# A change to a kernel

A Trainium2 kernel in raw Bass. Each change is traced through the code before it is run; then its result is given, and at the end why.

## The inputs

From the reference program:

~~~python
kernel_name = 'mk_prb_d2_jaxref_r8_2f1d19'
~~~

The reference program's inputs, by name, type and shape:

~~~text
L0_attn_x: float32 [8, 512, 128]
L0_attn_Wq: float32 [128, 128]
L0_attn_bq: float32 [128]
L0_attn_Wk: float32 [2, 128, 128]
L0_attn_bk: float32 [2, 128]
L0_attn_Wv: float32 [2, 128, 128]
L0_attn_bv: float32 [2, 128]
L0_attn_Wo: float32 [128, 128]
L0_attn_bo: float32 [128]
L0_attn_ln_g: float32 [128]
L0_attn_ln_b: float32 [128]
L0_ffn_router_w: float32 [8, 128]
L0_ffn_router_b: float32 [8]
L0_ffn_expert_w: float32 [8, 128, 128]
L0_ffn_expert_b: float32 [8, 128]
L1_attn_wq: float32 [128, 128]
L1_attn_wk: float32 [128, 128]
L1_attn_wv: float32 [128, 128]
L1_attn_wgq: float32 [128, 64]
L1_attn_wgk: float32 [128, 64]
L1_attn_wgv: float32 [128, 64]
L1_attn_r_out_w: float32 [64, 128]
L1_attn_gate_local_w: float32 [16, 8]
L1_attn_gate_remote_w: float32 [16, 8]
L1_attn_w_out: float32 [128, 128]
L1_ffn_gate_w: float32 [8, 128]
L1_ffn_w1: float32 [8, 128, 512]
L1_ffn_b1: float32 [8, 512]
L1_ffn_w2: float32 [8, 512, 128]
L1_ffn_b2: float32 [8, 128]
~~~

## The kernel

This version passes the check below. Parts that the changes do not touch are left out, as marked.

~~~python
from contextlib import ExitStack
import concourse.bass as bass
from concourse import mybir
F32 = mybir.dt.float32
BF16 = mybir.dt.bfloat16
I32 = mybir.dt.int32
ALU = mybir.AluOpType
ACT = mybir.ActivationFunctionType
AX = mybir.AxisListType.X
P = 128
EPS = 1e-5
NEG = -1e30
# ... lines 13 to 15 left out
        self.eng, self.sem, self.n = eng, sem, 0
# ... lines 17 to 28 left out
def build(nc, d, out, sorted0, sorted1, ydram):
    B, S, C = d["L0_attn_x"].shape
    E = d["L0_ffn_router_w"].shape[0]
    F = d["L1_ffn_w1"].shape[2]
# ... lines 33 to 35 left out
    T = S // P
    NT = B * T
    FC = F // P
    ROW = C + 2
    NT0 = sorted0.shape[0] // P
    NT1 = sorted1.shape[0] // P
    NT1U = NT1 - 1
# ... lines 43 to 54 left out
    with ctx:
        def sb(name, shape, dt=F32):
            return ctx.enter_context(nc.sbuf_tensor(name, shape, dt))
        def sem(name):
            return ctx.enter_context(nc.semaphore(name))
        x_all = sb("x_all", [P, NT, C])
        xr_all = sb("xr_all", [P, NT, ROW])
        xnT_all = sb("xnT_all", [C, B * (W + S)])
        w2 = sb("w2", [P, E * FC, C])
        b1T = sb("b1T", [P, E * FC])
# ... lines 65 to 71 stand in the diff
        lower = sb("lower", [P, P], BF16)
        block1 = sb("block1", [P, H])
# ... lines 74 to 90 left out
        ones_row = sb("ones_row", [1, P])[:, :]
        bv_bc = sb("bv_bc", [P, NK, C])
        rb_bc = sb("rb_bc", [P, E])
# ... lines 94 to 102 stand in the diff
        wgq = sb("wgq", [C, 2 * LAT])
        wgk = sb("wgk", [C, 2 * LAT])
        wgv = sb("wgv", [C, LAT])
        rout = sb("rout", [2 * LAT, 2, C])
        wout = sb("wout", [C, C])
# ... lines 108 to 126 left out
        kidx = sb("kidx", [P, NT1])
        cmp_ = sb("cmp_", [P, NT1 * E])
# ... lines 129 to 131 left out
        kexp = sb("kexp", [P, NT1])
        expert = sb("expert", [P, 2, NT1], I32)
# ... lines 134 to 139 left out
        SPACE = 20620
        arena = sb("arena", [P, SPACE + E * F])
        w1 = arena[:, SPACE:SPACE + E * F].rearrange("p (e f) -> p e f", e=E)
# ... lines 143 to 145 left out
        def view(n, parts=P, dt=F32):
            a = arena[0:parts, at[0]:at[0] + n]
            at[0] += n
            assert at[0] <= limit[0], at[0]
            return a if dt == F32 else a.bitcast(dt)
        psum = ctx.enter_context(nc.psum_tensor("psum", [P, 8, 512], F32))
# ... lines 152 to 154 left out
        s_w3 = sem("s_w3")
        s_const = sem("s_const")
        s_pool = sem("s_pool")
        s_pre = [sem(f"s_pre{n}") for n in range(2)]
        s_chain = sem("s_chain")
        s_achain = sem("s_achain")
# ... lines 161 to 166 stand in the diff
        s_xn = sem("s_xn")
        s_tp = sem("s_tp")
# ... lines 169 to 191 left out
        start_views()
        raw = view(6 * C).rearrange("p (n c) -> p n c", n=6)
# ... lines 194 to 202 stand in the diff
                eng.dma_start(dst, src).then_inc(sem_, 16)
        def x_loads(sp):
            for b in range(B):
                sp.dma_start(x_all[:, b * T:(b + 1) * T, :], x_v[:, b * T:(b + 1) * T, :]).then_inc(s_x[b], 16)
        def setup_loads(act):
            load_list(act, s_w, [
# ... lines 209 to 214 left out
                (raw_e, d["L0_ffn_expert_w"].rearrange("e o c -> o e c")),
                (raw_b, d["L1_ffn_b1"].rearrange("e (j f) -> (e j) f", f=P)),
# ... lines 217 to 227 stand in the diff
            load_list(sp, s_w2, [
                (glr[:, 0, :], d["L1_attn_gate_local_w"].rearrange("h e -> (h e)").partition_broadcast(P)),
                (glr[:, 1, :], d["L1_attn_gate_remote_w"].rearrange("h e -> (h e)").partition_broadcast(P)),
# ... lines 231 to 233 left out
                (wgq[:, 0:LAT], d["L1_attn_wgq"]),
                (wgk[:, 0:LAT], d["L1_attn_wgk"]),
# ... lines 236 to 255 stand in the diff
            ch.after(g.memset(onesb[:, :], 1.0))
            ch.after(g.memset(b3[:, :], 0.0))
            ch.after(g.memset(ones_row, 1.0))
            ch.after(g.memset(xnT_all[:, :].rearrange("p (b n) -> p b n", b=B)[:, :, 0:W], 0.0))
            ch.after(g.memset(pre_row, 0.0))
# ... lines 261 to 276 left out
            ch.after(g.iota(kidx[:, :], pattern=[[1, NT1]], base=0, channel_multiplier=0,
                            allow_small_or_imprecise_dtypes=True))
            ch.sync()
            def keep(view, pattern, base, mult, fill=0.0, op=ALU.is_ge):
                ch.link(g.affine_select(out=view, in_=view, compare_op=op, fill=fill, base=base, pattern=pattern,
                                        channel_multiplier=mult))
            keep(ident[:, :], [[-1, P]], 0, 1, 1.0, ALU.not_equal)
            ch.link(g.iota(pre_row[:, C + 1:C + 2].bitcast(I32), pattern=[[0, 1]], base=BAD_ROW,
# ... lines 285 to 301 left out
            ch.link(g.tensor_tensor(tmp, ident[:, 0:64], ident[:, 64:P], ALU.add))
            ch.link(g.tensor_tensor(tmp[:, 0:32], tmp[:, 0:32], tmp[:, 32:64], ALU.add))
            ch.link(g.tensor_tensor(tmp[:, 0:16], tmp[:, 0:16], tmp[:, 16:32], ALU.add))
# ... lines 305 to 310 stand in the diff
                pe.transpose(psum[:, 3, i * C:(i + 1) * C], raw[:, i, :], ident[:, :])
            pe.transpose(psum[:, 2, 0:C], raw[:, 4, :], ident[:, :])
            pe.transpose(psum[:, 4, C:2 * C], raw[:, 5, :], ident[:, :])
            for i in range(2):
                pe.transpose(psum[:, 4, 2 * C + i * E:2 * C + (i + 1) * E], raw_r[:, i, :], ident[0:E, 0:E])
            mm = pe.transpose(psum[:, 4, 3 * C:3 * C + E * FC], raw_b, ident[0:E * FC, 0:E * FC])
            mm.then_inc(s_tr, 1)
            for e in range(E):
                mm = pe.transpose(psum[:, 5 + e // 4, (e % 4) * C:(e % 4 + 1) * C], raw_e[:, e, :], ident[:, :])
            mm.then_inc(s_tr, 1)
        def setup_pe_bias(pe):
            pe.wait_ge(s_seta, 2)
            pe.wait_ge(s_setv, 4)
            pe.matmul(psum[0:1, 2, C:2 * C], lnb[:, :], woT[:, :], start=True, stop=False)
            pe.matmul(psum[0:1, 2, C:2 * C], ones_row[:, 0:1], bo_row[:, :], start=False, stop=True).then_inc(s_tr, 1)
        def setup_act(act):
            act.wait_ge(s_w, 16 * N_W)
# ... lines 328 to 334 left out
            act.activation(weT, psum[:, 5:7, :].rearrange("p a (b c) -> p (a b) c", c=C), ACT.Copy).then_inc(s_seta, 1)
        N_SETA = 5
        def setup_dve(v):
            v.wait_ge(s_tr, 1)
            v.tensor_tensor(wqT[:, :], psum[:, 3, 0:C], ident[:, :], ALU.add).then_inc(s_setv, 1)
            v.tensor_tensor(wkT.rearrange("p (k c) -> p k c", k=NK),
                            psum[:, 3, C:3 * C].rearrange("p (k c) -> p k c", k=NK),
                            ident[:, :].unsqueeze(1).to_broadcast([P, NK, C]), ALU.add).then_inc(s_setv, 1)
            v.tensor_tensor(wvT[:, 0, :], psum[:, 3, 3 * C:4 * C], ident[:, :], ALU.add).then_inc(s_setv, 1)
# ... lines 344 to 370 stand in the diff
            v.wait_ge(s_const, 3)
            ch.link(v.tensor_reduce(head_m[:, :], block1[:, :].rearrange("p (g h) -> p h g", g=G), AX, ALU.add))
            ch.after(v.tensor_scalar(head_m[:, :], head_m[:, :], SCORE, None, ALU.mult))
            ch.after(v.tensor_scalar(gk_m[:, :], block1[0:64, :], SCORE, None, ALU.mult))
            ch.after(v.tensor_scalar(wgk[:, 0:LAT], wgk[:, 0:LAT], NL / S, None, ALU.mult))
            ch.after(v.tensor_scalar(wgv[:, :], wgv[:, :], NL / S, None, ALU.mult))
            ch.after(v.tensor_scalar(wout[:, :], wout[:, :], 0.5, None, ALU.mult))
            ch.link(v.tensor_tensor(glr[:, :, :], glr[:, :, :], wq1[:, :].unsqueeze(1).to_broadcast([C, 2, C]),
                                    ALU.mult))
# ... lines 380 to 382 left out
            v.engine_nop().then_inc(s_l1, 1)
# ... lines 384 to 392 left out
        s_yl = [sem(f"s_yl{r}") for r in range(4)]
        s_yu = sem("s_yu")
        s_rn = sem("s_rn")
        NP2 = B // 2
        def flat(a, n):
            return a[:, n:n + 1, :].rearrange("p a c -> p (a c)")
        def variances(v, ch, i):
# ... lines 400 to 402 left out
            ch.after(v.tensor_tensor(rs, me, mo, ALU.subtract))
            ch.link(v.tensor_tensor(q, qe, qo, ALU.add))
            ch.link(v.tensor_tensor(rs, rs, rs, ALU.mult))
            ch.link(v.scalar_tensor_tensor(out=rs, in0=rs, scalar=C / 4.0, in1=q, op0=ALU.mult, op1=ALU.add))
            v.tensor_scalar(rs, rs, 1.0 / C, EPS, ALU.mult, ALU.add).then_inc(s_stat, 1)
        def inverses(v, ch, i):
            m, rs = (a[:, i * 2 * T:(i + 1) * 2 * T] for a in (mean, rstd))
            ch.link(v.reciprocal(rs, rs))
            ch.link(v.scalar_tensor_tensor(out=m, in0=m, scalar=-0.5, in1=rs, op0=ALU.mult, op1=ALU.mult))
# ... lines 412 to 460 left out
        def root(act, layer, i):
            rs = rstd[:, i * 2 * T:(i + 1) * 2 * T]
            act.wait_ge(s_stat, i + (NP2 * layer + 1))
# ... lines 464 to 476 left out
        def gather_pool(g, p):
            for b in (2 * p, 2 * p + 1):
                if p >= 2:
                    g.wait_ge(s_yu, 2 * (p - 1))
                for t in range(T):
                    g.indirect_dma_start(out=yl[b % 4][:, t, :], out_offset=None, in_=ydram[0:NT0 * P, :],
                                         in_offset=bass.IndirectOffsetOnAxis(ap=slot[:, 0, b * T + t:b * T + t + 1],
                                                                             axis=0),
                                         bounds_check=NT0 * P - 1, oob_is_err=False).then_inc(s_yl[b % 4], 16)
        def norm1_statistics(v, ch, i):
            for b in (2 * i, 2 * i + 1):
                v.wait_ge(s_yl[b % 4], 64 * (i // 2 + 1))
# ... lines 489 to 499 left out
        def norm1_inverses(v, ch, i):
            v.wait_ge(s_root, NP2 + i + 1)
            inverses(v, ch, i)
            v.engine_nop().then_inc(s_rn, 1)
# ... lines 504 to 519 left out
        def route_first(v, ch):
            ch.link(v.tensor_reduce(top[:, :], lg[:, :, :], AX, ALU.max))
            ch.link(v.tensor_tensor(ra[:, :, :], lg[:, :, :], bc_e(top[:, :]), ALU.subtract))
            v.engine_nop().then_inc(s_rt, 1)
# ... lines 524 to 529 left out
        def route_mask(v, ch, layer):
# ... lines 531 to 534 left out
            v.engine_nop().then_inc(s_rt, 1)
# ... lines 536 to 555 left out
        def route_slots(v, ch, layer):
            nt = NT1 if layer else NT0
            c3 = cmp_[:, 0:E * NT].rearrange("p (e t) -> p e t", e=E)
            ch.link(v.tensor_tensor(c3, cnt[:, :].unsqueeze(2).to_broadcast([P, E, NT]),
                                    big_t[:, :].unsqueeze(1).to_broadcast([P, E, NT]), ALU.is_gt))
# ... lines 561 to 569 left out
            ch.link(v.tensor_tensor(dst2[:, :], src2[:, :], cnt[:, :], ALU.subtract))
            ch.link(v.tensor_scalar(dst2[:, :], dst2[:, :], float(P), None, ALU.mult))
            ch.link(v.tensor_tensor(rd[:, :, :], rd[:, :, :], dst2[:, :].unsqueeze(1).to_broadcast([P, NT, E]),
                                    ALU.add))
            for c, m in ((0, m1), (1, m2))[:layer + 1]:
                ch.link(v.tensor_tensor(rc[:, :, :], rd[:, :, :], m[:, :, :], ALU.mult))
                ch.link(v.tensor_reduce(slotf[:, :], rc[:, :, :], AX, ALU.add))
                ch.link(v.tensor_copy(slot[:, c, :], slotf[:, :]))
            v.engine_nop().then_inc(s_slot, 1)
            c4 = cmp_[:, 0:nt * E].rearrange("p (k e) -> p k e", e=E)
            ch.link(v.tensor_tensor(c4, kidx[:, 0:nt].unsqueeze(2).to_broadcast([P, nt, E]),
                                    src2[:, :].unsqueeze(1).to_broadcast([P, nt, E]), ALU.is_ge))
            ch.link(v.tensor_reduce(kexp[:, 0:nt], c4, AX, ALU.add))
            ch.link(v.tensor_scalar(expert[:, layer, 0:nt], kexp[:, 0:nt], float(E - 1), None, ALU.min))
            v.engine_nop().then_inc(s_exp, 1)
        def routing0_dve(v):
# ... lines 586 to 593 left out
            v.engine_nop().then_inc(s_rt, 1)
# ... lines 595 to 599 left out
        def routing0_pe(pe):
            pe.wait_ge(s_rt, 2)
            m = mb[:, :, :].rearrange("p t e -> p (t e)")
            pe.matmul(psum[:, 6, 0:NT * E], lower[:, :], m, start=True, stop=True)
            pe.matmul(psum[:, 7, 0:NT * E], onesb[:, 0:P], m, start=True, stop=True).then_inc(s_rps, 1)
        def scatter_pool(g, layer, choice, dst):
            g.wait_ge(s_slot, layer + 1)
            g.wait_ge(s_xn, B * (layer + 1))
# ... lines 608 to 616 stand in the diff
        NKN = T * NK * H
        NQN = T * H
# ... lines 619 to 626 left out
        a_uq = [view(S) for _ in range(2)]
        a_tk = [view(2 * S) for _ in range(2)]
        a_sq = [view(S) for _ in range(2)]
# ... lines 630 to 632 left out
        a_kh = [view(2 * S).rearrange("p (t k c) -> p t k c", t=T, k=NK) for _ in range(2)]
# ... lines 634 to 639 left out
        g_y = [view(4 * C).rearrange("p (j c) -> p j c", j=4) for _ in range(2)]
        g_xT = [view(4 * P) for _ in range(2)]
        g_x = [view(4 * C).rearrange("p (j c) -> p j c", j=4) for _ in range(3)]
        a_o = [view(S).rearrange("p (t c) -> p t c", t=T) for _ in range(2)]
        yl = [view(T * C).rearrange("p (t c) -> p t c", t=T) for _ in range(4)]
# ... lines 645 to 648 left out
        (a_q, a_tqr, a_uqr, a_zqr, a_sqr, a_nsq, a_nsu, a_k, a_tkr, a_ukr, a_k2r, a_red, a_root, b_all) = (
            sem(n) for n in ("a_q a_tqr a_uqr a_zqr a_sqr a_nsq a_nsu a_k a_tkr a_ukr a_k2r a_red a_root "
# ... lines 651 to 672 left out
        def group_turn_pe(pe, k):
# ... lines 674 to 676 left out
            for j in range(4):
                mm = pe.transpose(psum[:, 1, j * P:(j + 1) * P], g_x[k % 3][:, j, :], ident[:, :])
            mm.then_inc(g_xTp, 1)
        def group_turn_act(act, k):
# ... lines 681 to 683 left out
            act.activation(g_xT[k % 2], psum[:, 1, :], ACT.Copy).then_inc(g_xTr, 1)
        def group_pe(pe, k):
            if k:
                pe.wait_ge(g_yr, k)
# ... lines 688 to 699 stand in the diff
            if k >= 2:
                act.wait_ge(g_st[k % 2], 16 * (k // 2))
            act.activation(g_y[k % 2].rearrange("p j c -> p (j c)"), psum[:, 3, :], ACT.Copy).then_inc(g_yr, 1)
        def feat_pe(pe, prev, cur):
            if cur:
                b, r = batch(cur), cur[0] % 2
                pe.wait_ge(a_uqr, b + 1)
                pe.matmul(psum[:, r, :], b3[:, 0:C], onesb[:, :], start=True, stop=False)
                pe.matmul(psum[:, r, :], wqT[:, :], xnT(b), start=False, stop=True).then_inc(a_q, 1)
                pe.wait_ge(a_ukr, b + 1)
                for t in range(T):
                    o = psum[:, 2 + 2 * r + t // 2, (t % 2) * 2 * C:(t % 2 + 1) * 2 * C]
# ... lines 712 to 721 stand in the diff
                for t in range(T):
                    mm = pe.matmul(psum[:, 6 + r, t * H:(t + 1) * H], a_sq[r][:, t * P:(t + 1) * P],
# ... lines 724 to 727 left out
        def feat_act(act, prev, cur):
            if cur:
                b, r = batch(cur), cur[0] % 2
                act.wait_ge(a_q, b + 1)
                act.wait_ge(a_zqr, b + 1)
                act.activation(a_uq[r], psum[:, r, :], ACT.Tanh, scale=0.5).then_inc(a_tqr, 1)
                act.wait_ge(a_k, b + 1)
                act.wait_ge(a_ukr, b + 1)
                act.activation(a_tk[r], keys_psum(r), ACT.Tanh, scale=0.5).then_inc(a_tkr, 1)
            if prev:
                b = batch(prev)
                act.wait_ge(a_ukr, b + 3)
                act.wait_ge(a_red, b + 1)
                act.activation(a_k2, a_uk[:, bass.ds(b * 2 * S, 2 * S)], ACT.Square, bias=1.0).then_inc(a_k2r, 1)
# ... lines 742 to 746 left out
        def feat_dve(v, prev, cur):
            if cur:
                b, r = batch(cur), cur[0] % 2
                v.wait_ge(a_tqr, b + 1)
                v.scalar_tensor_tensor(out=a_uq[r], in0=a_uq[r], scalar=1.0, in1=psum[:, r, :], op0=ALU.add,
                                       op1=ALU.mult).then_inc(a_uqr, 1)
                v.wait_ge(a_uqr, b + 3)
                v.tensor_scalar(a_zqs[:, bass.ds(b * S, S)], a_uq[r], 1.0, None, ALU.add).then_inc(a_zqr, 1)
                v.wait_ge(a_tkr, b + 1)
                v.scalar_tensor_tensor(out=a_uk[:, bass.ds(b * 2 * S, 2 * S)], in0=a_tk[r], scalar=1.0,
                                       in1=keys_psum(r), op0=ALU.add, op1=ALU.mult).then_inc(a_ukr, 1)
            if prev:
                b, r = batch(prev), prev[0] % 2
                v.wait_ge(a_k2r, b + 1)
                v.tensor_reduce(a_nn[:, bass.ds(b * NN, NKN)], a_k2.rearrange("p (n e) -> p n e", e=HD), AX,
                                ALU.add).then_inc(a_red, 1)
                v.wait_ge(a_nsq, b + 2)
                v.tensor_copy(a_nn[:, bass.ds(b * NN + NKN, NQN)], psum[:, 6 + r, 0:NQN]).then_inc(a_nsu, 1)
        def roots_act(act):
            act.wait_ge(a_red, 1 + B)
            act.wait_ge(a_nsu, 2 + B)
            act.activation(a_nn, a_nn, ACT.Sqrt).then_inc(a_root, 1)
        def roots_dve(v):
# ... lines 770 to 772 left out
            v.wait_ge(a_zqr, 2 + B)
            v.wait_ge(a_sqr, B)
            v.sem_inc(b_all, 1)
        def state_pe(pe, three, two, one, turn, work):
            if two:
                b, r = batch(two), two[0] % 2
                pe.wait_ge(b_gs, b + 1)
                for k in range(NK):
                    mm = pe.transpose(psum[:, 2, k * C:(k + 1) * C], a_G[:, k, 0:C], ident[:, :])
# ... lines 782 to 791 left out
            if three:
                b = batch(three)
                pe.wait_ge(b_on, b + 1)
                for t in range(T):
                    mm = pe.transpose(psum[:, 6, t * P:(t + 1) * P], a_on[:, t, :], ident[:, :])
# ... lines 797 to 808 left out
                group_turn_pe(pe, k)
            if three:
# ... lines 811 to 817 stand in the diff
                                   start=False, stop=(t == T - 1), skip_group_check=True)
                mm.then_inc(b_wo, 1)
            if one:
                b, r = batch(one), one[0] % 2
                pe.wait_ge(b_kh, b + 1)
                for k in range(NK):
                    for t in range(T):
                        mm = pe.matmul(psum[:, 0, k * NG:(k + 1) * NG], a_kh[r][:, t, k, :],
                                       xr_all[:, bass.ds(b * T + t, 1), 0:NG].rearrange("p a c -> p (a c)"),
# ... lines 827 to 860 left out
        def state_dve(v, three, two, one):
            ch = Chain(v, s_chain)
            if three:
                v.wait_ge(b_sq, batch(three) + 1)
                ch.link(v.reciprocal(a_rl[:, :], a_ve[:, :]))
                v.scalar_tensor_tensor(out=a_nb[:, :], in0=mv4[:, :, 0], scalar=-1.0, in1=a_rl[:, :], op0=ALU.mult,
                                       op1=ALU.mult).then_inc(b_rl, 1)
# ... lines 868 to 872 left out
            if two:
# ... lines 874 to 882 left out
                v.tensor_tensor(a_bd, a_s[:, 0, :], bmask[:, :, :].rearrange("p h e -> p (h e)"),
                                ALU.mult).then_inc(b_bd, 1)
# ... lines 885 to 887 left out
            if one:
                b, r = batch(one), one[0] % 2
                v.scalar_tensor_tensor(out=a_kh[r].rearrange("p t k (h e) -> p (t k h) e", e=HD),
                                       in0=a_uk[:, bass.ds(b * 2 * S, 2 * S)].rearrange("p (n e) -> p n e", e=HD),
                                       scalar=1.0, in1=a_kn[:, :].unsqueeze(2).to_broadcast([P, NKN, HD]),
                                       op0=ALU.add, op1=ALU.mult).then_inc(b_kh, 1)
# ... lines 894 to 954 left out
        def ffn_sp(sp):
            sv = sorted1.rearrange("(n p) c -> p n c", p=P)
            def step(k, i, r):
                t = tile(k, i, r, -2)
                if t:
# ... lines 960 to 964 left out
                    sp.dma_start(f_w1[rr % 4], w1[:, bass.ds(e, 1), :].rearrange("p a f -> p (a f)")).then_inc(
                        f_w[rr % 4], 16)
                t = tile(k, i, r, 0)
                if t:
# ... lines 969 to 974 left out
                    sp.dma_start(f_x[rr], sv[:, bass.ds(n, 1), :].rearrange("p a c -> p (a c)")).then_inc(
                        f_ld[rr], 16)
            steps(sp, 0, 2, step)
        def ffn_pe(pe):
            def step(k, i, r):
                t = tile(k, i, r, 1)
                if t:
                    n, u, rr = t
                    pe.wait_ge(f_ld[rr], (u + 1) * 16)
                    pe.transpose(psum[:, rr % 2, 0:P], f_x[rr][:, 0:C], ident[:, :]).then_inc(f_xTp, 1)
# ... lines 985 to 1044 left out
        def ffn_pool(g):
            def step(k, i, r):
                t = tile(k, i, r, 0)
                if t:
# ... lines 1049 to 1053 left out
                    g.indirect_dma_start(out=ydram, out_offset=bass.IndirectOffsetOnAxis(
# ... lines 1055 to 1061 left out
        c_kz = [view(G * XP).rearrange("p (h n) -> p h n", h=G) for _ in range(2)]
        c_gq = [view(S) for _ in range(2)]
        c_gk = [view(LH * NL).rearrange("p (n h) -> p n h", h=LH) for _ in range(2)]
        c_gv = [view(G * LH * (HD + 1)).rearrange("p (j h e) -> p j h e", j=G, h=LH) for _ in range(2)]
        c_lg = view(S)
        c_lsx = [view(512) for _ in range(2)]
        c_sx = [view(512) for _ in range(2)]
        c_p = [view(512) for _ in range(2)]
        c_pp = [view(512) for _ in range(2)]
        c_pc = [view(512) for _ in range(2)]
        c_lp = [view(512) for _ in range(2)]
        c_lpT = [view(512) for _ in range(2)]
# ... lines 1074 to 1076 left out
        c_t = [view(T * 2 * H).rearrange("p (a n) -> p a n", a=2) for _ in range(2)]
# ... lines 1078 to 1081 left out
        c_v = [view((NB + 1) * G * HE).rearrange("p (n g h e) -> p n g h e", n=NB + 1, g=G, h=G) for _ in range(2)]
        c_q = [mix0[:, k * S:(k + 1) * S] for k in range(2)]
        c_xp8 = wkv[:, :]
        c_cb, c_cbT = mix0[:, 2 * S:3 * S], mix0[:, 3 * S:4 * S]
# ... lines 1086 to 1091 left out
        def ring_uses():
            seq = list(first)
            for b in range(B):
                for half, names in enumerate((even, odd)):
                    for n in names:
                        owner = b + (n[0] == "+") - (n[0] == "-")
                        if 0 <= owner < B:
                            seq.append((n.lstrip("+-"), owner))
                    seq += behind.get((b, half), [])
            seq += [(n, B - 1) for n in ("remT", "remo", "cbT", "out")]
            return {use: k for k, use in enumerate(seq)}
# ... lines 1103 to 1108 stand in the diff
            k = uses_of[name, b]
            return psum[:, 4 + k % 4, :], r_rdy[k % 4], r_free[k % 4], k // 4 + 1
# ... lines 1111 to 1114 left out
        def emptied(eng, name, b):
            _, _, free, n = slot_of(name, b)
            eng.wait_ge(free, n)
        def attn1_init(g, r):
            ch = Chain(g, s_pool)
            g.sem_clear(s_pool)
# ... lines 1121 to 1134 left out
            ch.after(g.tensor_copy(c_v[r].rearrange("p n g h e -> p (n g) h e")[:, :, :, HD],
                                   quad[:, :].unsqueeze(1).to_broadcast([P, (NB + 1) * G, G])))
            ch.link(g.tensor_copy(c_gv[r][:, :, :, HD:HD + 1],
                                  gm[:, :].unsqueeze(1).unsqueeze(3).to_broadcast([P, G, LH, 1])))
            g.engine_nop().then_inc(c_init, 1)
        def attn1_pe(pe):
# ... lines 1141 to 1145 left out
            def rows_turned(b):
                pe.wait_ge(s_xn, B + b + 1)
                o, rdy = begin("xT", b)
                for t in range(T):
                    mm = pe.transpose(o[:, t * P:(t + 1) * P], xr_all[:, b * T + t, 0:C], ident[:, :])
                mm.then_inc(rdy, 1)
            def logits(i):
                emptied(pe, "xT", 2 * i + 1)
                o, rdy = begin("lg", i)
                for t in range(2 * T):
                    mm = pe.matmul(o[:, t * E:(t + 1) * E], xnT(2 * i + t // T, t % T * P, (t % T + 1) * P),
                                   rwT[:, 1, :], start=True, stop=True, skip_group_check=True)
# ... lines 1158 to 1162 left out
            def routing1():
# ... lines 1164 to 1167 left out
                pe.matmul(o[:, NT * E:2 * NT * E], onesb[:, 0:P], m, start=True, stop=True).then_inc(rdy, 1)
            def project(name, b):
# ... lines 1170 to 1180 left out
                elif name == "G":
                    for n in range(NB):
                        k, t = n % G, n // G
                        og = o[W * k:W * k + W, 0:T * 2 * H].rearrange("p (a t h) -> p a t h", a=2, t=T)
                        mm = pe.matmul(og[:, :, t, :], xnT(b, n * W, (n + 1) * W),
                                       wg16[:, :, :].rearrange("p a h -> p (a h)"), start=True, stop=True,
                                       skip_group_check=True)
                elif name == "GX":
# ... lines 1189 to 1192 left out
                    mm = pe.matmul(o[:, G * LAT:G * LAT + NL], wgk[:, :], c_xp, start=True, stop=True,
                                   skip_group_check=True)
# ... lines 1195 to 1198 left out
            def scores(u):
# ... lines 1200 to 1204 left out
                if u:
                    pe.wait_ge(c_sxr, 2 * u)
                for tt in range(2):
                    for k in range(G):
# ... lines 1209 to 1214 left out
                        if n == 0:
                            for g in range(G):
                                row = slice(W * g, W * g + W)
                                o = psum[0:W, g, 0:256].rearrange("p (h c m) -> p h c m", h=G, c=2)
                                mm = pe.matmul(o[:, :, 0, :], eye32[row, :], negs[row, :], start=False, stop=True,
                                               skip_group_check=True)
# ... lines 1221 to 1334 left out
        def attn1_act(act):
# ... lines 1336 to 1370 left out
            def pooled_rows(b):
                if b < B:
                    act.wait_ge(c_xpr, 2 * b + 1)
                    act.activation(c_xp8.rearrange("p (n h) -> p n h", h=LH),
                                   c_xp.unsqueeze(2).to_broadcast([C, NL, LH]), ACT.Copy).then_inc(c_xpr, 1)
# ... lines 1376 to 1379 left out
            def probs(b, t):
# ... lines 1381 to 1383 left out
                act.wait_ge(c_sxr, j + 1)
# ... lines 1385 to 1461 left out
                    logits(2)
# ... lines 1463 to 1468 stand in the diff
                    v.tensor_reduce(c_xp, xnT(b).rearrange("p (n e) -> p n e", n=NL), AX, ALU.add).then_inc(c_xpr, 1)
            def latent_operands(b):
                if b < B:
                    o, free = filled(v, "GX", b)
                    v.tensor_tensor(c_gk[b % 2][0:LAT, :, :],
                                    o[0:LAT, G * LAT:G * LAT + NL].unsqueeze(2).to_broadcast([LAT, NL, LH]),
                                    gk_m[:, 0:LH].unsqueeze(1).to_broadcast([LAT, NL, LH]), ALU.mult)
                    v.tensor_tensor(c_gv[b % 2][:, :, :, 0:HD],
                                    o[:, 0:G * LAT].rearrange("p (j h e) -> p j h e", j=G, h=LH),
                                    gm[:, :].unsqueeze(1).unsqueeze(3).to_broadcast([P, G, LH, HD]),
                                    ALU.mult).then_inc(free, 1)
            def window_softmax(u):
# ... lines 1481 to 1483 left out
                for tt in range(2):
# ... lines 1485 to 1487 left out
                    ch.link(v.copy_predicated(cur, later[:, :].bitcast(I32).unsqueeze(1).unsqueeze(1)
                                              .to_broadcast([P, G, G, W]), sv[:, :, :, 0, :]))
# ... lines 1490 to 1492 left out
                        v.wait_ge(c_pr, j - 1)
# ... lines 1494 to 1499 stand in the diff
                sv = o[:, 0:n * LH].rearrange("p (n h) -> p n h", h=LH)
# ... lines 1501 to 1504 left out
                v.tensor_tensor(c_lsx[t % 2][:, 0:n * LH].rearrange("p (n h) -> p n h", h=LH), sv,
                                c_lmx.unsqueeze(1).to_broadcast([P, n, LH]), ALU.subtract).then_inc(free, 1)
                v.wait_ge(free, slot_of(f"L{t}", b)[3])
            def split(b, t):
                o, free = filled(v, f"T{t}", b)
                ov = o.rearrange("p (g q) -> p g q", g=G)
                for part, m in ((c_pp, m_prev), (c_pc, m_cur)):
                    ins = v.tensor_tensor(part[t % 2].rearrange("p (g q) -> p g q", g=G), ov,
                                          m[:, :, :].rearrange("p k q -> p (k q)").unsqueeze(1).to_broadcast([P, G, P]),
                                          ALU.mult)
                ins.then_inc(free, 1)
            def normalise(b, s):
# ... lines 1517 to 1523 left out
                ch.link(v.scalar_tensor_tensor(out=c_rs, in0=gl, scalar=1.0, in1=c_rs,
                                               op0=ALU.add, op1=ALU.mult))
                v.tensor_tensor(c_lg[:, 2 * s * C:2 * (s + 1) * C].rearrange("p (n e) -> p n e", e=HD), ov[:, :, 0:HD],
                                c_rs.unsqueeze(2).to_broadcast([P, 2 * H, HD]), ALU.mult)
                v.tensor_tensor(c_rem[:, 2 * s * LAT:2 * (s + 1) * LAT].rearrange("p (n e) -> p n e", e=HD),
                                lv[:, :, 0:HD], c_lrs.unsqueeze(2).to_broadcast([P, 2 * LH, HD]),
                                ALU.mult).then_inc(free, 1)
                v.wait_ge(free, slot_of(f"O{s}", b)[3])
            def joined(b):
# ... lines 1533 to 1535 left out
                v.scalar_tensor_tensor(out=c_cb.rearrange("p (n e) -> p n e", e=HD),
                                       in0=c_t[b % 2][:, 1, :].unsqueeze(2).to_broadcast([P, T * H, HD]), scalar=1.0,
                                       in1=o.rearrange("p (n e) -> p n e", e=HD), op0=ALU.add,
                                       op1=ALU.mult).then_inc(free, 1)
# ... lines 1540 to 1549 left out
            latent_operands(0)
            window_softmax(0)
# ... lines 1552 to 1560 stand in the diff
                    norm1_statistics(v, ch, 3)
                if b == 2:
# ... lines 1563 to 1567 left out
                if b == 0:
                    norm1_inverses(v, ch, 1)
# ... lines 1570 to 1580 stand in the diff
                if b == 1:
                    for i in range(NP2):
# ... lines 1583 to 1590 left out
                    route_mask(v, ch, 1)
                normalise(b, 1)
# ... lines 1593 to 1598 stand in the diff
        s_ids = sem("s_ids")
        def ids1(g):
# ... lines 1601 to 1606 left out
        z_y = [view(2 * S).rearrange("p (k t c) -> p k t c", k=2, t=T) for _ in range(Z)]
# ... lines 1608 to 1625 left out
        def last_act(act):
            with act.Fori(0, B // Z) as i:
                for r in range(Z):
                    b = i * Z + r
                    act.wait_ge(z_ld[r], (i + 1) * 32)
                    for t in range(T):
                        ins = act.activation(z_y[r][:, 0, t, :], z_y[r][:, 0, t, :], ACT.Copy,
                                             scale=gate[:, 0, bass.ds(b * T + t, 1)])
                    ins.then_inc(z_s, 1)
        def last_dve(v):
            ch = Chain(v, s_chain)
            with v.Fori(0, B // Z) as i:
                for r in range(Z):
                    b = i * Z + r
                    v.wait_ge(z_ld[r], (i + 1) * 32)
                    for t in range(T):
                        n = b * T + t
                        xt = x_all[:, bass.ds(n, 1), :].rearrange("p a c -> p (a c)")
                        ch.after(v.scalar_tensor_tensor(out=xt, in0=z_y[r][:, 1, t, :],
                                                        scalar=gate[:, 1, bass.ds(n, 1)], in1=xt,
                                                        op0=ALU.mult, op1=ALU.add))
# ... lines 1647 to 1649 left out
                    xb = x_all[:, bass.ds(b * T, T), :]
# ... lines 1651 to 1654 left out
        def _(sp):
            x_loads(sp)
            late_loads(sp)
            groups_sp(sp)
            expert_loads(sp)
# ... lines 1660 to 1666 stand in the diff
        def _(g):
            setup_pool(g)
# ... lines 1669 to 1678 left out
            scatter_pool(g, 1, 0, sorted1)
            ids1(g)
            scatter_pool(g, 1, 1, sorted1)
            ffn_pool(g)
        @block.scalar
        def _(act):
# ... lines 1685 to 1700 left out
        def _(v):
            for s, n in [(a_uqr, 2), (a_zqr, 2), (a_ukr, 2),
                         (a_nsu, 2), (a_nsq, 1), (a_red, 1), (b_xu, 1)]:
# ... lines 1704 to 1712 left out
            norm1_statistics(v, ch, 0)
            norm1_inverses(v, ch, 0)
# ... lines 1715 to 1721 stand in the diff
        def _(pe):
# ... lines 1723 to 1725 left out
            setup_pe_bias(pe)
# ... lines 1727 to 1743 stand in the diff
        "L0_ffn_expert_w", "L0_ffn_expert_b", "L1_attn_wq", "L1_attn_wk", "L1_attn_wv", "L1_attn_wgq",
        "L1_attn_wgk", "L1_attn_wgv", "L1_attn_r_out_w", "L1_attn_gate_local_w", "L1_attn_gate_remote_w",
        "L1_attn_w_out", "L1_ffn_gate_w", "L1_ffn_w1", "L1_ffn_b1", "L1_ffn_w2", "L1_ffn_b2"]
def kernel(**inputs):
# ... lines 1748 to 1761 left out
    sorted1 = nc.dram_tensor("sorted1", (2 * rows + experts * P, shape[2] + 2), F32, kind="Internal").ap()
    ydram = nc.dram_tensor("ydram", (2 * rows, shape[2]), F32, kind="Internal").ap()
    build(nc, d, out, sorted0, sorted1, ydram)
    r = run_bass_kernel_spmd(nc, [arrays], core_ids=[0])
    return r.results[0]["out_0_dram"]
~~~

## The check

Each version is built for the chip and then run in the instruction-level simulator with its race detector on. The run must end, and the outputs must be finite and agree with the reference within bounds. A version can fail by a data race, a semaphore race, a deadlock, NaN or inf, wrong values, a read of memory that it has not written, or a refusal by the build. The simulator fills memory that was never written with NaN and refuses most reads of bytes that still belong to an earlier tile.

## Change 1, to the kernel above

~~~diff
--- before.py
+++ after.py
@@ -65,7 +65,6 @@
         b2_bc = sb("b2_bc", [P, E, C])
         mix0 = sb("mix0", [P, 2 * E * C])
         weT = mix0[:, 0:E * C].rearrange("p (e c) -> p e c", e=E)
-        eb_row = mix0[0:1, E * C:2 * E * C]
         pre_row = sb("pre_row", [P, ROW])[:, :]
         ident = sb("ident", [P, P])
         onesb = sb("onesb", [P, 512], BF16)
@@ -94,9 +93,14 @@
         lng = sb("lng", [C, 1])
         lnb = sb("lnb", [C, 1])
         bo_row = sb("bo_row", [1, C])
-        bo_all = sb("bo_all", [1, C])
-        bparts = sb("bparts", [3, 3, 3 * C], BF16)
-        b3 = sb("b3", [P, 3 * C], BF16)
+        spare = mix0[0:1, E * C:2 * E * C]
+        bo_all, bo_res = spare[:, 0:C], spare[:, C:2 * C]
+        bo_parts = spare[:, 2 * C:4 * C].bitcast(BF16).rearrange("o (k c) -> o k c", c=C)
+        BJ = 16
+        BP = (3 + E) * C // BJ
+        bias_all = sb("bias_all", [BP, 2, BJ])
+        bias_parts = sb("bias_parts", [BP, 3, BJ], BF16)
+        b3 = sb("b3", [P, (4 + E) * C], BF16)
         wq1 = sb("wq1", [C, C])
         wk1 = sb("wk1", [C, C])
         wv1 = sb("wv1", [C, C])
@@ -161,6 +165,8 @@
         s_tr = sem("s_tr")
         s_trc = sem("s_trc")
         s_bp = sem("s_bp")
+        s_b3 = sem("s_b3")
+        s_bo = sem("s_bo")
         s_setv = sem("s_setv")
         s_seta = sem("s_seta")
         s_phase = sem("s_phase")
@@ -194,9 +200,7 @@
         raw_e = view(E * C).rearrange("p (n c) -> p n c", n=E)
         raw_r = view(2 * C, parts=E).rearrange("p (n c) -> p n c", n=2)
         raw_b = view(P, parts=E * FC)
-        brow = view(3 * C, parts=3)
-        bres = view(3 * C, parts=3)
-        N_W = 15
+        N_W = 16
         GM_TMP = at[0]
         def load_list(eng, sem_, pairs):
             for dst, src in pairs:
@@ -217,11 +221,12 @@
                 (lng[:, :], d["L0_attn_ln_g"].rearrange("(c o) -> c o", o=1)),
                 (lnb[:, :], d["L0_attn_ln_b"].rearrange("(c o) -> c o", o=1)),
                 (bo_row[:, :], d["L0_attn_bo"].rearrange("(o c) -> o c", o=1)),
-                (brow[:, 0:C], d["L0_attn_bq"].partition_broadcast(3)),
-                (brow[:, C:3 * C], d["L0_attn_bk"].rearrange("k c -> (k c)").partition_broadcast(3)),
+                (bias_all[0:C // BJ, 0, :], d["L0_attn_bq"].rearrange("(p j) -> p j", j=BJ)),
+                (bias_all[C // BJ:3 * C // BJ, 0, :], d["L0_attn_bk"].rearrange("k (p j) -> (k p) j", j=BJ)),
+                (bias_all[3 * C // BJ:BP, 0, :], d["L0_ffn_expert_b"].rearrange("e (p j) -> (e p) j", j=BJ)),
                 (bv_bc[:, :, :], d["L0_attn_bv"].partition_broadcast(P)),
                 (rb_bc[:, :], d["L0_ffn_router_b"].partition_broadcast(P))])
-        N_W2 = 12
+        N_W2 = 11
         def late_loads(sp):
             sp.wait_ge(s_const, 2)
             sp.dma_start(s0_v, pre_row[:, 0:C].unsqueeze(1).to_broadcast([P, NT0, C])).then_inc(s_pre[0], 16)
@@ -236,20 +241,26 @@
                 (wgv[:, :], d["L1_attn_wgv"]),
                 (rout[0:LAT, 0, :], d["L1_attn_r_out_w"]),
                 (rout[LAT:2 * LAT, 1, :], d["L1_attn_r_out_w"]),
-                (wout[:, :], d["L1_attn_w_out"]),
-                (eb_row, d["L0_ffn_expert_b"].rearrange("(o e) c -> o (e c)", o=1))])
-        def expert_loads(sp):
-            for p in range(NP2):
-                for r in range(2):
-                    sp.wait_ge(s_yl[2 * (p % 2) + r], 64 * (p // 2 + 1))
-            v = sorted1.rearrange("(n p) c -> p n c", p=P)
-            sp.dma_start(v, pre_row.unsqueeze(1).to_broadcast([P, NT1, ROW])).then_inc(s_pre[1], 16)
+                (wout[:, :], d["L1_attn_w_out"])])
+            sp.wait_ge(s_bp, 5)
+            for k in range(3):
+                sp.dma_start(b3[k:k + 1, 0:(3 + E) * C].rearrange("o (p j) -> o p j", j=BJ),
+                             bias_parts[:, k, :]).then_inc(s_b3, 16)
             load_list(sp, s_w3, [
                 (w2[:, :, :], d["L1_ffn_w2"].rearrange("e (j f) h -> f (e j) h", f=P)),
                 (b2_bc[:, :, :], d["L1_ffn_b2"].partition_broadcast(P))])
+            v = sorted1.rearrange("(n p) c -> p n c", p=P)
+            sp.dma_start(v, pre_row.unsqueeze(1).to_broadcast([P, NT1, ROW])).then_inc(s_pre[1], 16)
+            sp.wait_ge(s_bp, 10)
+            for k in range(3):
+                sp.dma_start(b3[k:k + 1, (3 + E) * C:(4 + E) * C], bo_parts[:, k, :]).then_inc(s_bo, 16)
+        def expert_loads(sp):
             sp.wait_ge(s_yu, 2 * NP2)
             sp.wait_ge(s_phase, 3)
-            sp.dma_start(w1, d["L1_ffn_w1"].rearrange("e h f -> h e f")).then_inc(s_w3, 16)
+            for e in range(E):
+                sp.wait_ge(c_sxr, 12 + 6 * e)
+                sp.dma_start(w1[:, e, :], d["L1_ffn_w1"][e]).then_inc(s_w3, 16)
+        N_W3 = 2 + E
         def setup_pool(g):
             ch = Chain(g, s_pool)
             ch.after(g.memset(ident[:, :], 0.0))
@@ -305,6 +316,9 @@
             ch.link(g.tensor_tensor(gm[:, :], tmp[:, 0:8], tmp[:, 8:16], ALU.add))
             g.engine_nop().then_inc(s_const, 1)
         def setup_pe(pe):
+            pe.wait_ge(s_pool, 2)
+            for _ in range(28):
+                pe.matmul(psum[:, 0, :], onesb[:, 0:P], onesb[:, :], start=True, stop=True)
             pe.wait_ge(s_const, 2)
             pe.wait_ge(s_w, 16 * N_W)
             for i in range(4):
@@ -344,27 +358,24 @@
             v.tensor_tensor(wvT[:, 1, :], psum[:, 2, 0:C], ident[:, :], ALU.add).then_inc(s_setv, 1)
         def setup_dve_bias(v):
             v.wait_ge(s_tr, 3)
-            v.tensor_copy(bo_all[:, :], psum[0:1, 2, C:2 * C]).then_inc(s_setv, 1)
+            v.tensor_copy(bo_all, psum[0:1, 2, C:2 * C]).then_inc(s_setv, 1)
         N_SETV = 5
         def biases_pool(g):
             g.wait_ge(s_w, 16 * N_W)
-            g.tensor_copy(bparts[:, 0, :], brow).then_inc(s_bp, 1)
-            g.wait_ge(s_bp, 1)
-            g.tensor_tensor(bres, brow, bparts[:, 0, :], ALU.subtract).then_inc(s_bp, 1)
-            g.wait_ge(s_bp, 2)
-            g.tensor_copy(bparts[:, 1, :], bres).then_inc(s_bp, 1)
-            g.wait_ge(s_bp, 3)
-            g.tensor_tensor(bres, bres, bparts[:, 1, :], ALU.subtract).then_inc(s_bp, 1)
-            g.wait_ge(s_bp, 4)
-            g.tensor_copy(bparts[:, 2, :], bres).then_inc(s_bp, 1)
-            g.wait_ge(s_bp, 5)
-            for k in range(3):
-                g.tensor_scalar(bparts[:, k, :], bparts[:, k, :], ident[0:3, k:k + 1], None, ALU.mult).then_inc(s_bp, 1)
-            g.wait_ge(s_bp, 8)
-            g.tensor_tensor(bparts[:, 0, :], bparts[:, 0, :], bparts[:, 1, :], ALU.add).then_inc(s_bp, 1)
-            g.wait_ge(s_bp, 9)
-            g.tensor_tensor(b3[0:3, :], bparts[:, 0, :], bparts[:, 2, :], ALU.add).then_inc(s_bp, 1)
-        N_BP = 10
+            split_pool(g, bias_all[:, 0, :], bias_all[:, 1, :], bias_parts, 0)
+            g.wait_ge(s_setv, N_SETV)
+            split_pool(g, bo_all, bo_res, bo_parts, 5)
+        def split_pool(g, whole, rest, parts, n):
+            g.tensor_copy(parts[:, 0, :], whole).then_inc(s_bp, 1)
+            g.wait_ge(s_bp, n + 1)
+            g.tensor_tensor(rest, whole, parts[:, 0, :], ALU.subtract).then_inc(s_bp, 1)
+            g.wait_ge(s_bp, n + 2)
+            g.tensor_copy(parts[:, 1, :], rest).then_inc(s_bp, 1)
+            g.wait_ge(s_bp, n + 3)
+            g.tensor_tensor(rest, rest, parts[:, 1, :], ALU.subtract).then_inc(s_bp, 1)
+            g.wait_ge(s_bp, n + 4)
+            g.tensor_copy(parts[:, 2, :], rest).then_inc(s_bp, 1)
+            g.wait_ge(s_bp, n + 5)
         def layer1_dve(v):
             ch = Chain(v, s_chain)
             v.wait_ge(s_w2, 16 * N_W2)
@@ -608,9 +619,16 @@
             g.wait_ge(s_pre[layer], 16)
             for t in range(NT):
                 if layer:
-                    g.wait_ge(c_sxr, 12 + (choice * NT + t) * 20 // (2 * NT))
-                else:
-                    g.wait_ge(a_zqr, 2 + t // 3 if t < 3 * B else 2 + B)
+                    g.wait_ge(c_pace, 42 + choice * NT + t)
+                elif t >= 3 * B:
+                    g.wait_ge(a_zqr, 2 + B)
+                elif t >= 3:
+                    if t % 3 == 0:
+                        g.wait_ge(a_zqr, 2 + t // 3)
+                    elif t % 3 == 1:
+                        g.wait_ge(a_ukr, 2 + t // 3)
+                    else:
+                        g.wait_ge(a_nsu, 1 + t // 3)
                 g.indirect_dma_start(out=dst, out_offset=bass.IndirectOffsetOnAxis(ap=slot[:, choice, t:t + 1], axis=0),
                                      in_=xr_all[:, t, :] if layer else xr_all[:, t, 0:C], in_offset=None, bounds_check=dst.shape[0] - 1,
                                      oob_is_err=False).then_inc(s_sc, 16)
@@ -688,12 +706,16 @@
             else:
                 pe.wait_ge(s_exp, 1)
             pe.wait_ge(g_xTr, k + 1)
+            chosen = []
             for j in range(4):
                 e = pe.value_load(expert[0:1, 0, 4 * k + j:4 * k + j + 1], min_val=0, max_val=E - 1)
-                o = psum[:, 3, j * C:(j + 1) * C]
-                pe.matmul(o, ones_row, eb_row[:, bass.ds(e * C, C)], start=True, stop=False)
-                mm = pe.matmul(o, g_xT[k % 2][:, j * P:(j + 1) * P],
-                               weT[:, bass.ds(e, 1), :].rearrange("p a c -> p (a c)"), start=False, stop=True)
+                pe.matmul(psum[:, 3, j * C:(j + 1) * C], onesb[:, 0:P], b3[:, bass.ds(e * C + 3 * C, C)],
+                          start=(j == 0), stop=False, skip_group_check=True)
+                chosen.append(e)
+            for j, e in enumerate(chosen):
+                mm = pe.matmul(psum[:, 3, j * C:(j + 1) * C], g_xT[k % 2][:, j * P:(j + 1) * P],
+                               weT[:, bass.ds(e, 1), :].rearrange("p a c -> p (a c)"), start=False, stop=True,
+                               skip_group_check=True)
             mm.then_inc(g_yp, 1)
         def group_act(act, k):
             act.wait_ge(g_yp, k + 1)
@@ -712,10 +734,11 @@
                     pe.matmul(o, onesb[:, 0:P], b3[:, C:3 * C], start=True, stop=False)
                     mm = pe.matmul(o, xnT(b, t * P, (t + 1) * P), wkT, start=False, stop=True)
                 mm.then_inc(a_k, 1)
+                if b == 0:
+                    routing0_pe(pe)
             if prev:
                 b, r = batch(prev), prev[0] % 2
                 if b == 0:
-                    routing0_pe(pe)
                     pe.wait_ge(s_rt, 3)
                 pe.wait_ge(a_sqr, b + 1)
                 pe.wait_ge(a_nsu, b + 1)
@@ -811,7 +834,8 @@
                 b = batch(three)
                 pe.wait_ge(b_oTs, b + 1)
                 pe.wait_ge(b_xu, b + 1)
-                pe.matmul(psum[:, 7, :], ones_row, bo_all[:, :].unsqueeze(1).to_broadcast([1, T, C]),
+                pe.matmul(psum[:, 7, :], onesb[:, 0:P],
+                          b3[:, (3 + E) * C:(4 + E) * C].unsqueeze(1).to_broadcast([P, T, C]),
                           start=True, stop=False, skip_group_check=True)
                 for t in range(T):
                     mm = pe.matmul(psum[:, 7, t * C:(t + 1) * C], a_oT[:, t * P:(t + 1) * P], wog[:, :],
@@ -1103,6 +1127,7 @@
         uses_of = ring_uses()
         r_rdy = [sem(f"r_rdy{n}") for n in range(4)]
         r_free = [sem(f"r_free{n}") for n in range(4)]
+        c_pace = sem("c_pace")
         (c_init, c_xpr, c_sr, c_sxr, c_pr, c_lpr, c_cbr) = (
             sem(n) for n in "c_init c_xpr c_sr c_sxr c_pr c_lpr c_cbr".split())
         def slot_of(name, b):
@@ -1463,6 +1488,8 @@
             remote("remT", B - 1)
             remote("cbT", B - 1)
         def attn1_dve(v, ch):
+            def pace():
+                v.engine_nop().then_inc(c_pace, 1)
             def pooled(b):
                 if b < B:
                     emptied(v, "xT", b)
@@ -1494,6 +1521,7 @@
                     v.tensor_tensor(c_sx[tt].rearrange("p (g h m) -> p g h m", g=G, h=G), cur,
                                     mx.unsqueeze(3).to_broadcast([P, G, G, W]), ALU.subtract).then_inc(c_sxr, 1)
                     v.wait_ge(c_sxr, j + 1)
+                    pace()
             def latent_softmax(b, t):
                 o, free = filled(v, f"L{t}", b)
                 n = (t + 1) * 16
@@ -1552,9 +1580,13 @@
             for b in range(B):
                 latent_softmax(b, 0)
                 latent_softmax(b, 1)
+                pace()
                 split(b, 0)
+                pace()
                 split(b, 1)
+                pace()
                 joined(b - 1)
+                pace()
                 if b == 0:
                     norm1_statistics(v, ch, 1)
                 if b == 1:
@@ -1570,11 +1602,15 @@
                 if b == 1:
                     norm1_inverses(v, ch, 3)
                 normalise(b, 0)
+                pace()
                 pooled(b + 1)
                 latent_softmax(b, 2)
                 latent_softmax(b, 3)
+                pace()
                 split(b, 2)
+                pace()
                 split(b, 3)
+                pace()
                 if b == 0:
                     norm1_statistics(v, ch, 2)
                     v.wait_ge(c_init, 2)
@@ -1593,6 +1629,8 @@
                 if b == 2:
                     route_slots(v, ch, 1)
                 onto_stream(b - 1)
+                pace()
+                pace()
             joined(B - 1)
             onto_stream(B - 1)
             ch.restart()
@@ -1660,7 +1698,7 @@
             sp.wait_ge(s_phase, 6)
             sp.wait_ge(s_sc, 16 * NT * 3)
             sp.wait_ge(s_exp, 2)
-            sp.wait_ge(s_w3, 48)
+            sp.wait_ge(s_w3, 16 * N_W3)
             ffn_sp(sp)
             last_sp(sp)
         @block.gpsimd
@@ -1715,7 +1753,7 @@
             v.wait_ge(s_phase, 3)
             attn1_dve(v, ch)
             phase_end(v, 2)
-            v.wait_ge(s_w3, 48)
+            v.wait_ge(s_w3, 16 * N_W3)
             ffn_dve(v)
             last_dve(v)
         @block.tensor
@@ -1727,17 +1765,18 @@
             pe.wait_ge(s_const, 3)
             pe.wait_ge(s_seta, N_SETA)
             pe.wait_ge(s_setv, N_SETV)
-            pe.wait_ge(s_bp, N_BP)
+            pe.wait_ge(s_b3, 48)
             pe.wait_ge(s_xT, B)
             two_deep(pe, feat_pe)
             pe.wait_ge(s_w2, 16 * N_W2)
+            pe.wait_ge(s_bo, 48)
             states(pe, state_pe, TURNS, WORKS)
             phase_done(pe)
             pe.wait_ge(s_phase, 3)
             pe.wait_ge(s_l1, 1)
             attn1_pe(pe)
             phase_end(pe, 2)
-            pe.wait_ge(s_w3, 48)
+            pe.wait_ge(s_w3, 16 * N_W3)
             ffn_pe(pe)
 _INS = ["L0_attn_x", "L0_attn_Wq", "L0_attn_bq", "L0_attn_Wk", "L0_attn_bk", "L0_attn_Wv", "L0_attn_bv",
         "L0_attn_Wo", "L0_attn_bo", "L0_attn_ln_g", "L0_attn_ln_b", "L0_ffn_router_w", "L0_ffn_router_b",
~~~

### Trace

1. The hunks in order.
 - `eb_row` goes. `bo_all`, `bo_res` and `bo_parts` move into row 0 of `mix0`; `bias_all` and `bias_parts` are new, and `b3` grows to (4+E)·C columns.
 - New semaphores `s_b3`, `s_bo`, `c_pace`.
 - `brow` and `bres` leave the arena; `N_W` becomes 16 and `N_W2` becomes 11.
 - `late_loads` takes the `b3` DMAs, the `w2`/`b2_bc` loads and the `sorted1` fill. `expert_loads` drops its `s_yl` waits and loads `w1` in E pieces, each behind a `c_sxr` wait.
 - `setup_pe` gains 28 matmuls into bank 0.
 - `biases_pool` is rewritten over `split_pool`.
 - `scatter_pool` paces on `c_pace`, `a_zqr`, `a_ukr` and `a_nsu`.
 - `group_pe` reorders bank 3's bias and data matmuls; `routing0_pe` moves earlier; the bank 7 bias comes from `b3`.
 - `attn1_dve` gains `pace()` calls.
 - Waits become `16 * N_W3`, `s_b3` 48 and `s_bo` 48.

2. Dimensions. `weT` is filled from `psum[:, 5:7, :]`, two banks of 512 cut into blocks of C, and the transposes write bank `5 + e // 4` at `(e % 4) * C`; with C = 128 that is E = 8. A bank of 512 feeds `a_uq[r]`, a view of S, so S = 512 and T = 4. The printed `norm1_statistics` calls run over i = 0, 1, 2, 3, and `norm1_inverses(v, ch, 3)` stands at b == 1, before `for i in range(NP2)`. So NP2 = 4, B = 8, NT = 32.

3. Is the new bias source complete? BJ = 16 and BP = 11·128/16 = 88. The loads fill partitions 0–7, 8–23 and 24–87, which is all 88. Two loads became three, so `N_W` 15 → 16 agrees; one load left the other list, so 12 → 11 agrees.

4. Is `b3` initialised and ordered? `g.memset(b3[:, :], 0.0)` covers all 128 partitions. `ch.sync()` follows later on that queue, and `biases_pool` increments `s_bp` only afterwards. The sync queue waits `s_bp` 5 before three DMAs write rows 0, 1, 2, columns 0:1408. The tensor queue waits `s_b3` 48, the full count of three DMAs, as the Trainium skill requires for landed data. The destination view is [1, 88, 16] against a source of [88, 16]; element order and count agree, though the builder's rule on the extra unit dimension is not shown.

5. Does the output bias close? Four `s_setv` increments come from `setup_dve`, and `tensor_copy(bo_all, ...)` is the fifth; the pool queue waits `N_SETV` = 5. `split_pool` with n = 5 takes `s_bp` from 5 to 10. The sync queue waits 10 and sends 3 × 16 to `s_bo`; `pe.wait_ge(s_bo, 48)` precedes `state_pe`. The spare row uses columns 1024–1535 of `mix0`, disjoint from `weT` at 0–1023. The bitcast of 2C fp32 gives 4C bf16, four parts, of which three are used.

6. Can the 28 matmuls read or collide? The chain's first two increments follow the memsets of `ident` and `onesb`, which matches `pe.wait_ge(s_pool, 2)`. They write bank 0 only, while the setup copies printed read banks 2 to 6. The first later use of bank 0 is PE's own.

7. `group_pe`, bank 3. At j = 0 `start=True` clears the bank's bits and writes columns 0:128. At j = 1, 2, 3 `start=False` meets clear bits and overwrites. The four data matmuls then meet set bits and add. The Trainium skill describes exactly this idiom for disjoint columns of one bank, so the values hold. The largest column is 7·128 + 384 + 128 = 1408, inside `b3`.

8. Layer-0 scatter pacing. Index t = 3 waits `a_zqr` 3, t = 4 `a_ukr` 3, t = 5 `a_nsu` 2, and t = 23 `a_nsu` 8. The preset for `a_zqr`, `a_ukr` and `a_nsu` is 2, and eight batches take each to 10. All are reachable.

9. Layer-1 scatter pacing on `c_pace`. The printed body of each b makes 4 calls up to `joined`, then 1 after `normalise`, 3 in the second half, and 2 at the end: 10 in all. `window_softmax` adds one per `tt`. A tile `tt` has G windows on 128 partitions, so S = 512 gives 4 tiles per batch and 4 paces. That is 14 per b and 112 in total. The waits run from 42 = 3·14 to 42 + 63 = 105. Reachable, and the start at three whole batches fits the count of four tiles per batch.

10. The `w1` pieces. The code is
 `for e in range(E): sp.wait_ge(c_sxr, 12 + 6 * e)`.
 For e = 0 the value is 12, for e = 3 it is 30, for e = 4 it is 36, for e = 7 it is 54. How high does `c_sxr` climb? The printed increment is the subtract into `c_sx[tt]`, `.then_inc(c_sxr, 1)`, once per `tt`, followed by `v.wait_ge(c_sxr, j + 1)`. `pe.wait_ge(c_sxr, 2 * u)` confirms two per u, and `act.wait_ge(c_sxr, j + 1)` in `probs` reads it as a plain tile index. With 4 tiles per batch the total is 8·4 = 32.

11. Could the total be larger? The removed scatter wait was `12 + (choice * NT + t) * 20 // (2 * NT)`, whose last value is 12 + 63·20//64 = 31, just inside 32. Its start, 12 = 3·4, is three batches of four tiles, as 42 = 3·14 is three batches of 14 paces. A count of 54 would need 27 values of u; the split into pairs of tiles gives 16. Some of `window_softmax` is left out, but a second increment per tile would break the `j + 1` waits as an index.

12. Consequence. The sync queue passes e = 0 to 3 and stops at e = 4, waiting for 36 while `c_sxr` rests at 32. Only 2 + 4 = 6 of the loads on `s_w3` are issued, 96 of the `16 * N_W3` = 160 required. After attention 1 the vector and tensor queues wait at `s_wait 160`, meaning `v.wait_ge(s_w3, 16 * N_W3)` and its twin on `pe`. The sync queue also never reaches `ffn_sp`. Nothing else increments `c_sxr` after the last window, so no engine can move.

13. Remaining places. `routing0_pe` now runs after batch 0's key matmuls. Its `s_rt` 2 and the banks 6 and 7 come ahead of the previous-batch work that waits `s_rt` 3; the vector side that raises `s_rt` is partly left out. Moving `w2`, `b2_bc` and the `sorted1` fill earlier writes dedicated tensors, and `scatter_pool` still waits `s_pre[layer]`.

14. Weighing. The bias path, bank 3 idiom and `c_pace` counts close on printed lines. The unreachable `c_sxr` values 36, 42, 48 and 54 stop the sync queue on every schedule. The forecast is a hang in the layer-1 attention to expert hand-over; the residual doubt is the omitted part of the window loop and the unit-dimension DMA of step 4.

Verdict before the run: it deadlocks (chance of passing: 9 in 100).

### Result

The version deadlocked.

~~~text
DeadlockException: Deadlock detected!
simulate(): machine quiescent with 7 timeline(s) still parked — deadlock:
  The program has branches, so an instruction said to be still to come may never run.
  Core 0: SP is stuck at I-133 (DMACopy, kernel.py:262): c_sxr (Sem225) is 32 and must be >= 36. Everything found on this core that adds to it has run; DVE I-5329 (TensorTensor, kernel.py:1521) is the last in program order.
  Core 0: ACT is stuck at I-2463 (Activation, kernel.py:1037): f_xTp (Sem186) is 0 and must be >= 1. PE I-11109 (Matmult, kernel.py:1008) would add 1, but comes 1 instruction after I-11108, where PE is stuck; 22 more instructions would add to it.
  Core 0: DVE is stuck at I-5389 (EventSemaphore, just before kernel.py:1057): s_w3 (Sem110) is 96 and must be >= 160. SP I-133 (DMACopy, kernel.py:262) would add 16, but SP is stuck at it; 3 more instructions would add to it.
  Core 0: PL is stuck at I-1488 (EventSemaphore, just before kernel.py:1078): f_idr (Sem192) is 0 and must be >= 1. DVE I-5390 (TensorCopy, kernel.py:1057) would add 1, but comes 1 instruction after I-5389, where DVE is stuck; 22 more instructions would add to it.
  Core 0: PE is stuck at I-11108 (EventSemaphore, just before kernel.py:1008): s_w3 (Sem110) is 96 and must be >= 160. SP I-133 (DMACopy, kernel.py:262) would add 16, but SP is stuck at it; 3 more instructions would add to it.
~~~

## Trying a fix

Steps 10 to 12 found this fault: SP needs `c_sxr` 36, the e = 4 wait, against a final 32. DVE and PE see `s_w3` 96 of 160; ACT and PL wait behind them. A repair must keep all eight paced thresholds at or below 32.

~~~diff
--- before.py
+++ after.py
@@ -259,5 +259,5 @@
             sp.wait_ge(s_phase, 3)
             for e in range(E):
-                sp.wait_ge(c_sxr, 12 + 6 * e)
+                sp.wait_ge(c_sxr, 12 + 2 * e)
                 sp.dma_start(w1[:, e, :], d["L1_ffn_w1"][e]).then_inc(s_w3, 16)
         N_W3 = 2 + E
~~~

The thresholds become 12 to 26, all below the 32 that the run reached, so all eight pieces of `w1` issue and `s_w3` reaches 160. The arena guards `s_yu` and `s_phase` 3 stay ahead of the loop, and each vector increment of `c_sxr` is waited for before the next. PL already passed the `c_pace` waits. The remaining risk is a race or a wrong value in the expert phase or the final comparison, which the stop may have hidden. Chance of passing: 88 in 100.

The patched version passed the check.

The patched version passed, so all eight `w1` pieces load and the race and value checks hold too; it was not run on a chip. The patch cures the fault: each wait is reachable, and the pacing on `c_sxr` stays. It gives up the spacing of six tiles between pieces for two. The pass covers the hunks together; no run tested one alone.

## Why change 1 failed

The rule comes from the code: a wait must not exceed the total that its semaphore can reach. Before the change `w1` was one DMA behind `s_yu` and `s_phase`, with no `c_sxr` wait, and the scatter waits on `c_sxr` peaked at 31.

A chip would be harmed too: the Trainium skill's page on hangs names an unsatisfiable set of semaphore waits as a cause. A chip was not run.

The trace in hindsight. The forecast was right, and by the true cause. Step 10 decided it, and step 12 followed it to the parked queues.

One slip: step 12 writes "`s_wait 160`", a name that does not exist; the semaphore is `s_w3`.

Steps 10 and 11 rested partly on left-out lines of `window_softmax` and `probs` for one increment per tile; the final count in the message settles that. Its three more adding instructions after e = 4 confirm E = 8 from step 2. Step 6 takes `s_pool` counts from a chain helper whose body is left out. The unit-dimension DMA of step 4 was no refusal, and the patched version passed with it in place, as it did with the bias path, the bank 3 idiom and the `c_pace` counts.

To carry over. When a change paces a loop on a semaphore, compute the wait of the last trip and compare it with the total of all increments that can ever reach that semaphore.
